# A change to a kernel

A Trainium2 kernel in raw Bass. Each change is traced through the code before it is run; then its result is given, and at the end why.

## The inputs

From the reference program:

~~~python
kernel_name = 'mk_hybrid_d1_jaxref_r4_6a0e86'
~~~

The reference program's inputs, by name, type and shape:

~~~text
L0_attn_a_x: float32 [4, 1024, 256]
L0_attn_a_w_qkv: float32 [768, 256]
L0_attn_a_w_gated: float32 [256, 256]
L0_attn_a_w_proj: float32 [256, 256]
L0_attn_a_gn_weight: float32 [256]
L0_attn_a_gn_bias: float32 [256]
L0_attn_b_time_maa_x: float32 [256]
L0_attn_b_time_maa_wkvrg: float32 [5, 256]
L0_attn_b_tm_w1: float32 [256, 160]
L0_attn_b_tm_w2: float32 [5, 32, 256]
L0_attn_b_time_decay: float32 [256]
L0_attn_b_td_w1: float32 [256, 64]
L0_attn_b_td_w2: float32 [64, 256]
L0_attn_b_time_faaaa: float32 [16, 16]
L0_attn_b_Wr: float32 [256, 256]
L0_attn_b_Wk: float32 [256, 256]
L0_attn_b_Wv: float32 [256, 256]
L0_attn_b_Wg: float32 [256, 256]
L0_attn_b_Wo: float32 [256, 256]
L0_attn_b_ln_w: float32 [256]
L0_attn_b_ln_b: float32 [256]
L0_ffn_Wg: float32 [8, 256]
L0_ffn_bg: float32 [8]
L0_ffn_w1: float32 [8, 512, 256]
L0_ffn_w2: float32 [8, 256, 256]
~~~

## The kernel

This version passes the check below. Parts that the changes do not touch are left out, as marked.

~~~python
from contextlib import ExitStack
import concourse.bass as bass
from concourse import mybir
ALU = mybir.AluOpType
ACT = mybir.ActivationFunctionType
F32 = mybir.dt.float32
BF16 = mybir.dt.bfloat16
AX = mybir.AxisListType.X
P = 128
C = 256
KT = C // P
B, T = 4, 1024
TILES = B * T // P
TPB = T // P
# ... lines 15 to 24 left out
EARLY_XT, EARLY_LOGITS, EARLY_ROWS = 6, 4, 3
# ... lines 26 to 28 left out
def early_logits(home):
    at = EARLY_XT * UNROLL * C
    return home[:, at:at + TILES * NE].rearrange("p (i e) -> p i e", e=NE)
# ... lines 32 to 36 left out
def moments(dve, stats, scratch, mean, vare, step, first, n):
# ... lines 38 to 40 left out
    dve.tensor_tensor(apart, even[:, :, 1], odd[:, :, 1], ALU.subtract).then_inc(step, 1)
# ... lines 42 to 59 left out
def retention(nc, held, semaphores, d, x, x_loaded, x_stats, w_split, home, ident, in_room, w1, w1_loaded, rows, xn_rows, xn_stored, weight, router, gate_consts):
    with ExitStack() as ctx:
        PAIR = 2 * HD
        BUFFERS = 3
        def sb(name, shape, dt=F32):
            if name in in_room:
                return in_room[name]
            return ctx.enter_context(nc.sbuf_tensor("ret_" + name, shape, dt))
# ... lines 68 to 213 left out
        PAIRS = TPB // 2
# ... lines 215 to 228 left out
        def pairs_through(step):
            return sum(b * TPB + at <= step for b in range(B - 1) for at in PROJECTED_AT)
        def gn_read_through(step):
            reads = [(b * TPB + TPB + t, b * GN_STEPS + n) for b in range(B - 1) for t, n in ((3, 3), (4, 9))]
            return max([n for at, n in reads if at <= step], default=0)
        def projected_in(step):
            return [(b, pair) for b in range(B - 1) for pair, at in enumerate(PROJECTED_AT) if b * TPB + at == step]
        with nc.Block() as block:
# ... lines 237 to 288 left out
            def _(pool):
# ... lines 290 to 304 left out
                def x_low(i):
                    pool.wait_ge(xnt_high_ready, i + 1)
                    pool.wait_ge(xnt_ready, i + 1)
                    pool.tensor_tensor(one_pass(xnt_low[:, i % 4, :, :]), xnt[:, i % 2, :, :], xnt_high[:, i % 4, :, :],
                                       ALU.subtract).then_inc(xnt_low_ready, 1)
# ... lines 310 to 328 left out
                def gn_factors(b):
# ... lines 330 to 336 left out
                    pool.tensor_tensor(gn_shift[:], gn_b[:], gn_shift[:], ALU.subtract).then_inc(gn_factors_ready, 1)
                def split_low(n):
                    pool.wait_ge(w_high_ready, n + 1)
                    pool.tensor_tensor(one_pass(w_low[:, n % 2, :]), w_raw[:, n % 2, :], w_high[:, n % 2, :],
                                       ALU.subtract).then_inc(w_low_ready, 1)
                def split_weights_low():
                    pool.wait_ge(qkv_high_ready, 3)
                    pool.tensor_tensor(one_pass(gate_low[:]), w_gate[:], gate_high[:], ALU.subtract).then_inc(qkv_low_ready, 1)
                    pool.tensor_tensor(one_pass(qk_low[:]), w_qk[:], qk_high[:], ALU.subtract).then_inc(qkv_low_ready, 1)
                    pool.tensor_tensor(one_pass(v_low[:]), w_v[:], v_high[:], ALU.subtract).then_inc(qkv_low_ready, 1)
# ... lines 347 to 386 left out
            def _(act):
                def split_weights_high():
                    act.wait_ge(first_consts_loaded, 16 * len(first_consts))
                    act.wait_ge(early_consts_loaded, 16 * len(early_consts))
                    act.activation(one_pass(gate_high[:]), w_gate[:], ACT.Copy).then_inc(qkv_high_ready, 1)
                    act.activation(one_pass(qk_high[:]), w_qk[:], ACT.Copy).then_inc(qkv_high_ready, 1)
                    act.activation(one_pass(v_high[:]), w_v[:], ACT.Copy).then_inc(qkv_high_ready, 1)
                def x_transposed(i):
                    act.wait_ge(xt_in_psum, i + 1)
                    act.activation(one_pass(xnt_high[:, i % 4, :, :]), ps_xt.rearrange("p (k t) -> p k t", k=KT), ACT.Copy) \
                        .then_inc(xnt_high_ready, 1)
                    act.activation(xnt[:, i % 2, :, :], ps_xt.rearrange("p (k t) -> p k t", k=KT), ACT.Copy) \
# ... lines 399 to 408 left out
                def spread_q(i):
# ... lines 410 to 412 left out
                    for h in range(2):
                        act.activation(q_par[:, i % 2, :, h, :], qkt[:, i % 2, 0:KT, :], ACT.Copy, scale=par_of[:, h:h + 1]) \
                            .then_inc(q_par_ready, 1)
                def y_out(i):
                    b, t = step_of(i)
                    act.wait_ge(y_in_psum, i + 1)
                    act.activation(yt[:, b % 2, :, t * P:(t + 1) * P], ps_y.rearrange("p (k t) -> p k t", k=KT),
                                   ACT.Copy).then_inc(yt_ready, 1)
                def v_out(i):
                    act.wait_ge(v_in_psum, i + 1)
                    act.activation(v[:, i % BUFFERS, :], ps_v, ACT.Copy).then_inc(v_ready, 1)
                    for k in range(KT):
                        pairs = v_heads[:, i % BUFFERS, k * HPT:(k + 1) * HPT, :]
                        own = bass.AP(pairs.tensor, pairs.offset, [pairs.ap[0], [4 * HD, HPT // 2], [3 * HD, 2], [1, HD]])
                        act.activation(own, ps_v[:, k * P:(k + 1) * P].rearrange("p (n two e) -> p n two e", two=2, e=HD),
                                       ACT.Copy).then_inc(v_ready, 1)
# ... lines 429 to 432 left out
                def qk_out(i):
                    act.wait_ge(qkt_in_psum, i + 1)
                    act.activation(qkt[:, i % 2, :, :], ps_qkt[:].rearrange("p (j t) -> p j t", j=4),
                                   ACT.Copy).then_inc(qkt_ready, 1)
                def split_high(n):
# ... lines 438 to 440 left out
                    act.activation(one_pass(w_high[:, n % 2, :]), w_raw[:, n % 2, :], ACT.Copy).then_inc(w_high_ready, 1)
                def normed(b, n):
                    act.wait_ge(gn_factors_ready, (b + 1) * GN_FACTORS)
                    if b > 0:
                        act.wait_ge(out_in_psum, b * PAIRS)
# ... lines 446 to 477 left out
                def take_xt(n):
                    act.wait_ge(early_xt_in_psum, n + 1)
                    act.activation(early_xt[n], early_bank[n], ACT.Copy).then_inc(early_xt_by_act, 1)
# ... lines 481 to 493 left out
                act.activation(logits_t, ps_qk[:], ACT.Copy).then_inc(early_logits_t_ready, 1)
# ... lines 495 to 497 left out
            def _(pe):
# ... lines 499 to 622 left out
                def projection(b, pair, into):
                    pe.wait_ge(gated_ready, b * 4 + (2 if pair < PAIRS // 2 else 4))
# ... lines 625 to 666 left out
                def early_transposes(n):
                    pe.wait_ge(x_added, (B - 1) * PAIRS)
# ... lines 669 to 699 left out
                for pair in range(PAIRS):
# ... lines 701 to 712 left out
            def _(dve):
# ... lines 714 to 731 left out
                def norm_first():
                    dve.wait_ge(first_rstd, 1)
                    for i in range(FIRST):
                        dve.tensor_scalar(xn[:, i, :], x[:, i, :], mean[:, 0, i:i + 1], rstd[:, 0, i:i + 1],
                                          ALU.subtract, ALU.mult).then_inc(xn_ready, 1)
# ... lines 737 to 748 left out
                def mask(i):
# ... lines 750 to 752 left out
                    dve.tensor_tensor(probs[:].rearrange("p g k h t -> p (g k h) t"),
                                      score[:].rearrange("p g (h t) -> p (g h) t", t=P),
                                      causal[:].unsqueeze(1).to_broadcast([P, NH, P]), ALU.mult).then_inc(probs_ready, 1)
                def add_state(i):
# ... lines 757 to 762 left out
                    dve.tensor_tensor(into[:], ps_state.rearrange("p (k e) -> p k e", k=KT),
                                      same_in_pair[:].unsqueeze(1).to_broadcast([P, KT, PAIR]), ALU.mult) \
# ... lines 765 to 780 left out
                def gn_variance(b):
                    dve.wait_ge(gn_step, b * GN_STEPS + 3)
                    dve.tensor_tensor(gn_dev[:], parts[:, :, :, 1], gn_mean[:].unsqueeze(2).to_broadcast([P, KT, 4]),
                                      ALU.subtract).then_inc(gn_step, 1)
# ... lines 785 to 802 left out
                def add_out(b, pair, source):
                    dve.wait_ge(out_in_psum, b * PAIRS + pair + 1)
                    two = x[:, b * TPB + 2 * pair:b * TPB + 2 * pair + 2, :]
                    dve.tensor_tensor(two, two, source.rearrange("p (n c) -> p n c", n=2), ALU.add).then_inc(x_added, 1)
                def stats_of_out(b, pair):
                    dve.wait_ge(x_added, b * PAIRS + pair + 1)
# ... lines 809 to 851 left out
                def centre_router():
                    dve.wait_ge(router_means_in_psum, 1)
                    dve.tensor_tensor(router[:], router_raw[:, 0:KT * 32].rearrange("p (k c) -> p k c", k=KT),
                                      ps_qk[:, 0:32].unsqueeze(1).to_broadcast([P, KT, 32]), ALU.subtract).then_inc(router_ready, 1)
# ... lines 856 to 874 left out
                for pair in range(PAIRS):
# ... lines 876 to 880 left out
NE = 8
DIGIT = (NE - 1).bit_length()
FF = 256
TOPK = 2
TOKENS = TILES * P
NTILES = TOPK * TILES + NE - 1
PADDED = -(-NTILES // UNROLL) * UNROLL
# ... lines 888 to 895 left out
SPILL = TOPK * TOKENS
Y_ROWS = SPILL + NTILES * P
BEST_STEPS = 5
SECOND_STEPS = 8
def scaled_logits(dve, logits, rstd, bank, h, i):
    return dve.tensor_tensor(logits[:, i:i + UNROLL, :], bank.rearrange("p (j r) -> p j r", j=UNROLL)[:, :, 32 * h:32 * h + NE],
                             rstd[:, i:i + UNROLL].unsqueeze(2).to_broadcast([P, UNROLL, NE]), ALU.mult)
def choose_best(dve, gate_consts, logits, hits, first, top, best, part, logits_ready, ready_before, step, done_before):
    (TOP, EQ, RANK, BEST, _) = range(done_before + 1, done_before + BEST_STEPS + 1)
    n = part.stop - part.start
    ranks = gate_consts[:, NE:2 * NE].unsqueeze(1).to_broadcast([P, n, NE])
    def of_part(ap):
        return ap.unsqueeze(2).to_broadcast([P, n, NE])
    dve.tensor_tensor(logits[:, part, :], logits[:, part, :], gate_consts[:, 0:NE].unsqueeze(1).to_broadcast([P, n, NE]), ALU.add) \
# ... lines 910 to 920 left out
def choose_second(dve, gate_consts, logits, hits, rest, first, second, top, best, gap, chosen, part, step, done_before):
    (REST, TOP, EQ, RANK, BEST, SECOND, _, _) = range(done_before + 1, done_before + SECOND_STEPS + 1)
    n = part.stop - part.start
    ranks = gate_consts[:, NE:2 * NE].unsqueeze(1).to_broadcast([P, n, NE])
    def of_part(ap):
        return ap.unsqueeze(2).to_broadcast([P, n, NE])
# ... lines 927 to 937 left out
    dve.tensor_tensor(gap[:, part], top[:, 1, part], top[:, 0, part], ALU.subtract).then_inc(step, 1)
    dve.wait_ge(step, SECOND)
    dve.tensor_tensor(chosen[:, part, :], first[:, part, :], second[:, part, :], ALU.add).then_inc(step, 1)
ROUTE_TILES = (("logits", TILES * NE), ("first", TILES * NE), ("second", TILES * NE), ("hits", TILES * NE), ("rest", TILES * NE),
               ("chosen", TILES * NE // 2), ("gap", TILES), ("top", TOPK * TILES), ("best", TOPK * TILES), ("mean", TILES), ("vare", TILES),
               ("rstd", TILES), ("scratch", 3 * TILES), ("expo", TILES))
def route_views(home):
    at, views = REC_COLUMNS, {}
    for n, columns in ROUTE_TILES:
        views[n] = home[:, at:at + columns]
        at += columns
# ... lines 949 to 952 left out
    for n in ("top", "best"):
        views[n] = views[n].rearrange("p (s i) -> p s i", s=TOPK)
    for n, at in (("both", TILES * NE), ("spare", 3 * TILES * NE)):
        views[n] = home[:, REC_COLUMNS + at:REC_COLUMNS + at + TOPK * TILES * NE].rearrange("p (s i e) -> p s i e", s=TOPK, e=NE)
    views["scratch"] = views["scratch"].rearrange("p (n i) -> p n i", n=3)
    return views
def experts(nc, held, semaphores, used, d, x, ln_stats, w_split, name, xn_rows, y_rows, xs_loaded, ys_stored, home, weight, rec_loaded, first_rows, ident, w_gate, gate_consts, w1, w2, w1_loaded, rows, xn_stored, out=None):
    with ExitStack() as ctx:
        def sb(n, shape, dt=F32):
            return ctx.enter_context(nc.sbuf_tensor(f"{name}_{n}", shape, dt))
        def ps(n, shape):
            return ctx.enter_context(nc.psum_tensor(f"{name}_{n}", shape, F32))
        def sem(n):
            semaphores.append(held.enter_context(nc.semaphore(f"{name}_{n}")))
            return semaphores[-1]
        CHOICES = TOPK * TILES
        PAIRS_MOST = 9
        E_COLUMNS = 2 * FF
        X_PLACES = 2
        constants = sb("constants", [P, width(F_ROUTE)])
# ... lines 973 to 984 stand in the diff
            mean, vare, rstd, scratch, top, best, gap, chosen = (views[n] for n in ("mean", "vare", "rstd", "scratch", "top", "best", "gap",
                                                                                    "chosen"))
        else:
            scratch = sb("scratch", [P, 3, TILES])
            mean = sb("mean", [P, TILES])
            vare = sb("vare", [P, TILES])
            rstd = weight[:, 0, :]
            top = sb("top", [P, TOPK, TILES])
            best = sb("best", [P, TOPK, TILES])
            gap = sb("gap", [P, TILES])
            chosen = sb("chosen", [P, NE, TILES], BF16)[:].rearrange("p e i -> p i e")
        offset = sb("offset", [P, TILES]) if ROUTED else weight[:, 1, :]
        silu_idle = sb("silu_idle", [P, 1])
        odds = sb("odds", [P, TILES])
        total = sb("total", [P, TILES])
        running = sb("running", [P, NE * TILES], BF16)
        slot = sb("slot", [P, TILES, NE])
        over = sb("over", [P, NE, TILES])
        tiles_of = sb("tiles_of", [P, NE])
# ... lines 1004 to 1013 stand in the diff
        joined = sb("joined", [P, NTILES])
        joined_bits = joined[:].bitcast(mybir.dt.uint32)
        partition_i = sb("partition_i", [P, NTILES], mybir.dt.uint32)
        number_i = sb("number_i", [P, NTILES], mybir.dt.uint32)
        spill_at = sb("spill_at", [P, NTILES])
        y_at = sb("y_at", [P, NTILES])
        second_y_at = sb("second_y_at", [P, NTILES])
        from_row = sb("from_row", [P, NTILES], mybir.dt.uint32)
        to_row = sb("to_row", [P, NTILES], mybir.dt.uint32)
        passed = sb("passed", [P, NTILES, NE])
        expert_f = sb("expert_f", [P, BEHIND + PADDED + 1])
        experts_f = sb("experts_f", [P, PADDED // UNROLL])
        experts_of = sb("experts_of", [P, PADDED // UNROLL], mybir.dt.int32)
        if ROUTED:
            last_rows = sb("last_rows", [P, UNROLL, C])
        with ExitStack() as routing:
            if ROUTED:
                logits, both, spare = (views[n] for n in ("logits", "both", "spare"))
            else:
                logits = early_logits(home)
                both, spare = (routing.enter_context(nc.sbuf_tensor(f"{name}_{n}", [P, TOPK, TILES, NE], F32)) for n in ("both", "spare"))
# ... lines 1035 to 1042 left out
            with ExitStack() as stage:
                at_row = home[:, 0:CHOICES * P // 2].bitcast(BF16).rearrange("p (i t two) -> p i t two", t=P, two=2)
                number = stage_sb("number", [P, 2, CHOICES // 2, NTILES, 2], BF16)
                in_its_tile = number[:, 1]
# ... lines 1047 to 1052 left out
        if out is not None:
            BACK = TOPK * UNROLL * C
            back = [ap.rearrange("p (s u c) -> p s u c", s=TOPK, u=UNROLL)
# ... lines 1056 to 1062 left out
        table_ready = sem("table_ready")
# ... lines 1064 to 1103 left out
        def moves_of(n):
            return slice(0 if 0 <= n + X_AHEAD < NTILES else 1, 2 if 0 <= n - ACT_LAG < NTILES else 1)
        def moved_in_bank(n):
            return ps_t[:, n % 2, :].rearrange("p (m k t) -> p m k t", m=2, k=KT)[:, moves_of(n)]
        def moves_through(n):
            return n + X_AHEAD + 1
        STEPS = TILES // UNROLL
        ROUNDS = STEPS // 4
        TURNS = PADDED // UNROLL
        HERE_FROM = ROUTED or EARLY_XT
        GROUPS = 4
        FOURS = CHOICES // 4
        PAIRS = (4, 12, 12, 4)
        PAIRS_AT = (0, 4, 16, 28, CHOICES // 2)
        HERE = 1 if ROUTED else ROUNDS
# ... lines 1119 to 1128 stand in the diff
                def store_rows(n):
                    sp.wait_ge(xn_ready, n - (ROUTED or EARLY_ROWS) + 1)
                    sp.dma_start(xn_rows.rearrange("(i p) c -> p i c", p=P)[:, n * UNROLL:(n + 1) * UNROLL, :],
                                 xn_of[n]).then_inc(xn_stored, 16)
                sp.dma_start(constants[:], d["f_route"]).then_inc(consts_loaded, 16)
                for tile, array in first_loads[EARLY_PIECES:]:
                    sp.dma_start(tile, array).then_inc(w1_loaded, 16)
                if ROUTED:
                    for tile, array in second_loads[:2]:
                        sp.dma_start(tile, array).then_inc(w2_loaded, 16)
                    store_rows(ROUTED)
                    for tile, array in second_loads[2:]:
                        sp.dma_start(tile, array).then_inc(w2_loaded, 16)
                else:
                    for n in range(EARLY_ROWS, STEPS):
# ... lines 1144 to 1154 left out
                for u in range(SLOTS):
                    sp.wait_ge(ys_stored[u], 16 * len(range(u, NTILES, SLOTS)))
# ... lines 1157 to 1166 left out
                if out is not None:
                    for n in range(STEPS):
                        if n >= BACKS:
                            store_out(n - BACKS)
                        for s in range(TOPK):
# ... lines 1172 to 1177 left out
                    for h in range(BACKS):
                        sp.wait_ge(back_loaded[h], 16 * TOPK * len(range(h, STEPS, BACKS)))
# ... lines 1180 to 1182 left out
            def _(pool):
# ... lines 1184 to 1198 left out
                pool.wait_ge(route_step, FROM_ROW)
                pool.wait_ge(xn_stored, 16 * STEPS if not ROUTED else 16)
                for n in range(NTILES + SCATTER_LAG):
                    if n < NTILES:
# ... lines 1203 to 1213 left out
                                                ys[:, m % SLOTS, :], None).then_inc(ys_stored[m % SLOTS], 16)
            @block.scalar
            def _(act):
                def take_logits(n):
                    columns = slice(0, P if ROUTED else UNROLL * P)
                    act.wait_ge(logits_t_in_psum, n + 1)
                    if n >= 1:
                        act.wait_ge(logits_in_psum, n)
                    act.activation(logits_t[:, columns], ps_l[:, columns], ACT.Copy).then_inc(logits_t_ready, 1)
                def norm(n):
                    for j in range(UNROLL):
                        i = n * UNROLL + j
                        op = act.activation(xn_of[n][:, j, :], x[:, i, :], ACT.Identity, bias=offset[:, i:i + 1], scale=rstd[:, i:i + 1])
                    op.then_inc(xn_ready, 1)
                def casts():
# ... lines 1229 to 1234 stand in the diff
                    act.activation(odds[:], gap[:], ACT.Exp).then_inc(odds_ready, 1)
                    act.wait_ge(odds_ready, 1)
                    act.activation(silu_idle[:], odds[:, 0:1], ACT.Silu)
                if ROUTED:
                    for k in range(KT):
                        act.wait_ge(xt_in_psum, k + 1)
                        act.activation(xt[:, 0, k, :], ps_xt[0][:, k, :], ACT.Copy).then_inc(xt_ready, 1)
                    take_logits(0)
                    act.wait_ge(ln_offset, 2)
                    norm(ROUTED)
                    casts()
                    shares()
                else:
                    for n in range(2):
                        act.wait_ge(xt_in_psum, n + 1)
                        act.activation(xt[:, n, :, :], ps_xt[n], ACT.Copy).then_inc(xt_ready, 1)
# ... lines 1251 to 1257 left out
                for g in range(GROUPS):
                    act.wait_ge(tiles_marked, g + 1)
                    for four in range(PAIRS_AT[g] // 2, PAIRS_AT[g + 1] // 2):
                        two_pairs = slice(2 * four, 2 * four + 2)
                        act.activation(number[:, 0, two_pairs, :, :], in_its_tile[:, two_pairs, :, :], ACT.Copy,
                                       scale=value[:, four:four + 1]).then_inc(choice_numbers, 1)
# ... lines 1264 to 1270 left out
                def move_high(n):
                    act.wait_ge(moved_in_psum, moves_through(n))
                    act.activation(one_pass(moved[:, n % 3, 0, moves_of(n)]), moved_in_bank(n), ACT.Copy).then_inc(moved_high, 1)
                def turn_of_loop(turn):
                    for n in range(turn * UNROLL, min((turn + 1) * UNROLL, NTILES)):
# ... lines 1276 to 1281 left out
                for n in range(NTILES, NTILES + ACT_LAG):
                    move_high(n)
                act.wait_ge(route_step, SHARE2)
                for n in range(STEPS if out is not None else 0):
                    act.wait_ge(back_loaded[n % BACKS], (n // BACKS + 1) * 16 * TOPK)
                    for j in range(UNROLL):
                        returned = back[n % BACKS][:, 1, j, :]
                        act.activation(returned, returned, ACT.Copy,
                                       scale=weight[:, 1, n * UNROLL + j:n * UNROLL + j + 1]).then_inc(weighted, 1)
            @block.tensor
            def _(pe):
# ... lines 1293 to 1337 left out
                pe.wait_ge(route_step, CHOSEN_ALL)
                through = running[:].rearrange("p (e i) -> p e i", e=NE)
                before = ps_a[:, 0:NE * TILES].rearrange("p (e i) -> p e i", e=NE)
                pe.matmul(ps_a[:, 0:NE * TILES], tri[:], chosen.rearrange("p i e -> p (e i)"), start=True, stop=False)
# ... lines 1342 to 1345 left out
                for g in range(GROUPS):
                    pe.wait_ge(rows_marked, g + 1)
                    for pair in range(PAIRS_AT[g], PAIRS_AT[g + 1]):
                        pe.wait_ge(choice_numbers, pair // 2 + 1)
                        for j in range(2):
                            place_of_four = 2 * (pair % 2) + j
                            mm = pe.matmul(ps_o[:, 0, place_of_four * NTILES:(place_of_four + 1) * NTILES],
                                           at_row[:, pair, :, j], number[:, 0, pair, :, j],
                                           start=(pair + j == 0), stop=(pair == CHOICES // 2 - 1 and j == 1))
                mm.then_inc(choices_in_psum, 1)
                def move(n):
# ... lines 1357 to 1363 left out
                    if x_tile < NTILES:
# ... lines 1365 to 1394 left out
                def turn_of_loop(turn):
                    packed = experts_at(turn)
                    for n in range(turn * UNROLL, min((turn + 1) * UNROLL, NTILES)):
# ... lines 1398 to 1402 left out
                        if n + 1 < NTILES:
                            offset[n + 1] = expert(packed, BEHIND + n % UNROLL + 1)
                            hidden(n + 1, offset[n + 1])
                    if turn == TURNS - 1:
                        for n in range(NTILES - LAG, NTILES):
                            if n + LAG < NTILES + ACT_LAG:
                                move(n + LAG)
                            output(n, n % UNROLL, offset[n])
                pe.wait_ge(route_step, FROM_ROW)
# ... lines 1412 to 1423 left out
            def _(dve):
                def done(op):
                    op.then_inc(route_step, 1)
                def after(step):
                    dve.wait_ge(route_step, step)
                def each(ap):
                    return ap.unsqueeze(2).to_broadcast([P, TILES, NE])
# ... lines 1431 to 1446 left out
                def choose(n):
                    half = slice(n * TILES // ROUNDS, (n + 1) * TILES // ROUNDS)
                    best_of(half, n, n * CHOSEN)
                    after(n * CHOSEN + BEST_STEPS)
                    second_of(half, n * CHOSEN + BEST_STEPS)
                def choose_last():
# ... lines 1453 to 1455 left out
                    after(SECOND_STEPS + BEST_STEPS)
# ... lines 1457 to 1464 left out
                    choose(0)
                    scale()
                    dve.wait_ge(logits_scaled, 1)
                    choose(1)
                after(CHOSEN_ALL)
                dve.wait_ge(constants_ready, 6)
                done(dve.tensor_tensor_scan(running[:], goes_on[:], chosen.rearrange("p i e -> p (e i)"), 0.0, ALU.mult, ALU.add))
                dve.wait_ge(counts_in_psum, 1)
                dve.wait_ge(consts_loaded, CONSTS)
                done(dve.tensor_tensor(over[:], ps_l[:, 0:NE].unsqueeze(2).to_broadcast([P, NE, TILES]),
                                       fills[:].unsqueeze(1).to_broadcast([P, NE, TILES]), ALU.is_gt))
                after(OVER)
                done(dve.tensor_reduce(tiles_of[:], over[:], AX, ALU.add))
                after(TILES_OF)
                done(dve.tensor_tensor_scan(tiles_end[:], ones_row[:], tiles_of[:], 0.0, ALU.mult, ALU.add))
# ... lines 1480 to 1486 stand in the diff
                after(PLACED)
                done(dve.tensor_tensor(spare[:], slot[:].unsqueeze(1).to_broadcast([P, TOPK, TILES, NE]), both[:], ALU.mult))
# ... lines 1489 to 1515 stand in the diff
                    if g + 1 < GROUPS:
                        mark_tiles(g + 1)
                    mark_rows(g)
                dve.wait_ge(choices_in_psum, 1)
                sums = ps_o[:, 0, 0:4 * NTILES].rearrange("p (h u t) -> p h u t", h=2, u=2)
                done(dve.tensor_scalar(doubled[:], sums[:, :, 1, :], 2.0, None, ALU.mult))
                after(DOUBLED)
                done(dve.tensor_tensor(halves[:], doubled[:], sums[:, :, 0, :], ALU.add))
                after(HALVES)
                done(dve.scalar_tensor_tensor(joined[:], halves[:, 1, :], 4.0, halves[:, 0, :], ALU.mult, ALU.add))
                after(JOINED)
                done(dve.tensor_scalar(from_row[:], joined_bits, 16, TOKENS - 1, ALU.logical_shift_right, ALU.bitwise_and))
                done(dve.tensor_tensor(passed[:], tiles_end[:].unsqueeze(1).to_broadcast([P, NTILES, NE]),
                                       count_f[:, 0:NTILES].unsqueeze(2).to_broadcast([P, NTILES, NE]), ALU.is_le))
                after(PASSED)
                numbers = expert_f[:, BEHIND:BEHIND + NTILES]
                done(dve.tensor_reduce(numbers, passed[:], AX, ALU.add))
                after(EXPERT)
                done(dve.tensor_scalar(numbers, numbers, float(NE - 1), None, ALU.min))
                after(CLAMP)
                for n, k in enumerate(reversed(range(PACKS))):
# ... lines 1537 to 1539 left out
                    else:
                        dve.wait_ge(packing, n)
                        dve.scalar_tensor_tensor(experts_f[:], experts_f[:], float(NE), digits, ALU.mult, ALU.add) \
                            .then_inc(packing, 1)
                dve.wait_ge(packing, PACKS)
                done(dve.tensor_copy(experts_of[:], experts_f[:]))
                def rows_of_results():
                    done(dve.tensor_scalar(partition_i[:], joined_bits, 16, P - 1, ALU.logical_shift_right, ALU.bitwise_and))
                    done(dve.tensor_scalar(number_i[:], joined_bits, 23, CHOICES - 1, ALU.logical_shift_right, ALU.bitwise_and))
                    done(dve.scalar_tensor_tensor(spill_at[:], joined[:], 0.0, spill[:], ALU.is_equal, ALU.mult))
                    after(NUMBER)
                    done(dve.scalar_tensor_tensor(y_at[:], partition_i[:], float(TILES), number_i[:], ALU.mult, ALU.add))
                    done(dve.tensor_scalar(second_y_at[:], number_i[:], TILES - 0.5, float(TOKENS - TILES), ALU.is_gt, ALU.mult))
                    after(SECOND_Y_AT)
                    done(dve.tensor_tensor(y_at[:], y_at[:], second_y_at[:], ALU.add))
                    after(Y_SUM)
                    done(dve.tensor_tensor(to_row[:], y_at[:], spill_at[:], ALU.add))
                def shares_of_choices():
# ... lines 1558 to 1560 left out
                    done(dve.tensor_scalar(total[:], odds[:], 1.0, None, ALU.add))
                    after(SUM)
                    done(dve.reciprocal(weight[:, 0, :], total[:]))
                    after(SHARE)
                    done(dve.tensor_tensor(weight[:, 1, :], weight[:, 0, :], odds[:], ALU.mult))
# ... lines 1566 to 1569 left out
                def move_low(n):
                    dve.wait_ge(moved_high, moves_through(n))
                    dve.tensor_tensor(one_pass(moved[:, n % 3, 1, moves_of(n)]), moved_in_bank(n), moved[:, n % 3, 0, moves_of(n)],
                                      ALU.subtract).then_inc(moved_ready, 1)
# ... lines 1574 to 1578 left out
                def turn_of_loop(turn):
                    for n in range(turn * UNROLL, min((turn + 1) * UNROLL, NTILES)):
# ... lines 1581 to 1592 left out
                for n in range(NTILES - LAG, NTILES):
                    if n + LAG < NTILES + ACT_LAG:
                        move_low(n + LAG)
                    y_out(n, n % UNROLL)
                for n in range(STEPS if out is not None else 0):
                    dve.wait_ge(back_loaded[n % BACKS], (n // BACKS + 1) * 16 * TOPK)
                    if n == 0:
                        dve.wait_ge(route_step, SHARE)
                    for j in range(UNROLL):
                        i = n * UNROLL + j
                        dve.scalar_tensor_tensor(x[:, i, :], back[n % BACKS][:, 0, j, :], weight[:, 0, i:i + 1], x[:, i, :],
                                                 ALU.mult, ALU.add).then_inc(x_added, 1)
                    four = slice(n * UNROLL, (n + 1) * UNROLL)
                    dve.wait_ge(weighted, (n + 1) * UNROLL)
                    dve.wait_ge(x_added, n * (UNROLL + 1) + UNROLL)
                    dve.tensor_tensor(x[:, four, :], x[:, four, :], back[n % BACKS][:, 1, :, :], ALU.add).then_inc(x_added, 1)
# ... lines 1609 to 1615 stand in the diff
B_SHAPES = (("same_head", P), ("one_of", 4), ("earlier", 64), ("same_in_pair", 2 * HD), ("head_mean", P))
def width(constants):
    return sum(columns for _, columns in constants)
REC_COLUMNS = width(B_WEIGHTS + B_SHAPES)
HOME = REC_COLUMNS + TOPK * 4 * C + 8
def returned_rows(home):
    return [home[:, REC_COLUMNS + s * 4 * C:REC_COLUMNS + (s + 1) * 4 * C].rearrange("p (i c) -> p i c", i=4) for s in range(TOPK)]
def columns_of(constants):
    return {n: slice(width(constants[:i]), width(constants[:i + 1])) for i, (n, _) in enumerate(constants)}
NMIX = 5
LORA = 32
LORA_D = 64
TC = 512
CT = TC // P
CPB = T // TC
# ... lines 1631 to 1638 left out
def recurrence(nc, held, semaphores, used, d, x, x_stats, y_rows, home, weight, rec_loaded, first_rows, ident, xn_rows, w_gate, gate_consts, in_room, w1, w_split, w1_loaded, name="rec"):
    with ExitStack() as ctx:
# ... lines 1641 to 1647 left out
        def sb(n, shape, dt=F32):
            if n in in_room:
                return in_room[n]
            return ctx.enter_context(nc.sbuf_tensor(f"{name}_{n}", shape, dt))
# ... lines 1652 to 1656 left out
        at = columns_of(B_WEIGHTS + B_SHAPES)
        def const(n):
            return home[:, at[n]]
# ... lines 1660 to 1666 left out
        tm_w2_g = home[0:2 * LORA, at["b_tm_w2_g"]]
# ... lines 1668 to 1820 left out
        def of_blocks(ap, n):
            return ap.unsqueeze(2).to_broadcast([P, ap.shape[1], n])
# ... lines 1823 to 1826 left out
        with nc.Block() as block:
# ... lines 1828 to 1941 left out
            def _(act):
# ... lines 1943 to 1950 left out
                def tokens(c):
# ... lines 1952 to 1957 left out
                    act.activation(xnt[:, :, 0:1], last, ACT.Copy).then_inc(first_column, 1)
                    act.wait_ge(first_column, c + 1)
                    act.wait_ge(xt_in_psum, c + 1)
                    act.activation(xnt[:, :, 1:TC + 1].rearrange("p k (i t) -> p i k t", i=2),
                                   even[:].rearrange("p i (k t) -> p i k t", k=KT), ACT.Copy).then_inc(xnt_ready, 1)
# ... lines 1963 to 1980 left out
                def k_out(c):
                    act.wait_ge(k_in_psum, (c + 1) * KT)
                    act.activation(k[:], even[:], ACT.Copy).then_inc(k_ready, 1)
                def r_out(c):
                    act.wait_ge(r_in_psum, (c + 1) * KT)
                    act.activation(r[:], even[:], ACT.Copy).then_inc(r_ready, 1)
                def v_out(c):
                    act.wait_ge(v_in_psum, c + 1)
                    act.activation(v[:].rearrange("p i c -> p (i c)"), odd_columns, ACT.Copy).then_inc(v_ready, 1)
                def v_heads_out(c):
                    act.wait_ge(v_ready, c * 2 + 1)
                    act.activation(own_columns(v_flat, 0, CT * NH),
                                   v[:].rearrange("p i (n two e) -> p (i n) two e", two=2, e=HD), ACT.Copy).then_inc(v_ready, 1)
                def vt_out(c):
                    act.wait_ge(vt_in_psum, c + 1)
                    act.activation(vt[:].rearrange("p k (h t) -> p (k h) t", h=2), core[:, :, 0:Y0], ACT.Copy).then_inc(vt_ready, 1)
# ... lines 1997 to 2014 left out
                def copy(c, into, source):
                    act.activation(into, source, ACT.Copy).then_inc(k_copied, 1)
# ... lines 2017 to 2032 left out
                def parted(into, source):
                    for e in range(HEADS):
                        act.activation(into(e), source, ACT.Copy, scale=one_of[:, e:e + 1]).then_inc(r_parted, 1)
# ... lines 2036 to 2044 left out
                def mult_out(c):
# ... lines 2046 to 2050 left out
                    act.activation(s_mult[:, :, :, 1:SPC + 1], w[64][:].unsqueeze(2).to_broadcast([P, KT, PAIR, SPC]), ACT.Copy) \
                        .then_inc(s_mult_ready, 1)
                def k_rows_out(c):
                    if c >= 1:
                        act.wait_ge(gated, c * KT)
                    for h in range(2):
                        act.wait_ge(k_rows_in_psum, c * 2 + h + 1)
                        act.activation(silu_g[:, h, :], even[:, h, :], ACT.Copy).then_inc(k_rows_ready, 1)
                def y_raw(c, i):
# ... lines 2060 to 2065 left out
                    act.activation(y[:, :, i * P:(i + 1) * P].rearrange("p k (h t) -> p h k t", h=2),
                                   core[:, :, own].rearrange("p (h k) t -> p h k t", k=KT), ACT.Copy).then_inc(y_out, 1)
                def take_xt(c):
# ... lines 2069 to 2072 left out
                    act.activation(early_xt[c], early_bank[c][:], ACT.Copy).then_inc(early_xt_ready, 1)
                def take_logits(n):
# ... lines 2075 to 2079 left out
                    act.activation(hidden_d[rows, :], bank[rows, 0, :], ACT.Copy).then_inc(early_logits_t_ready, 1)
# ... lines 2081 to 2547 left out
            def _(dve):
                def step(op):
                    op.then_inc(chain, 1)
                def after(c, position):
                    dve.wait_ge(chain, c * CHAIN + position)
                def decay_product(c, n):
                    if n == 1:
                        dve.wait_ge(decay_ready, c + 1)
                    else:
                        after(c, {2: W2, 4: W4, 8: W8, 16: W16, 32: W32}[n])
# ... lines 2558 to 2572 left out
                def to_twos(c):
                    after(c, NEAR_1)
# ... lines 2575 to 2579 left out
                    after(c, K2)
                    step(dve.tensor_tensor(pairs[:, :, 0:1], fours(r)[:, :, 2:3], fours(k)[:, :, 0:1], ALU.mult))
                    after(c, R2)
                    step(dve.tensor_tensor(pairs[:, :, 1:3], fours(r)[:, :, 3:4].to_broadcast([P, KT * FOURS, 2]),
# ... lines 2584 to 2589 left out
                def to_fours(c):
                    after(c, NEAR_3)
                    raise_k(c, 2, blocks(k, 2)[:, :, 0, :], blocks(k, 2)[:, :, 0, :])
                    raise_r(c, 2)
                def k_to_eights(c):
                    after(c, K4)
# ... lines 2596 to 2598 left out
                def k_to_twelves(c):
                    after(c, K8)
# ... lines 2601 to 2610 left out
                def r_to_sixteens(c):
                    after(c, R8)
                    raise_r(c, 8)
                k_32_first = k_32[:].rearrange("p k b i -> p (k b) i")
                def k_to_32(c):
                    after(c, W16)
# ... lines 2617 to 2622 left out
                def k_to_64(c):
                    after(c, K32)
# ... lines 2625 to 2629 left out
                def r_to_64(c):
                    after(c, R32)
# ... lines 2632 to 2641 left out
                def times_v_23(c):
# ... lines 2643 to 2645 left out
                    dve.tensor_tensor(near_23[:, :, :, 0:2], sums[:, :, :, 0:2], of_four[:, :, :, 0:1].to_broadcast([P, KT, FOURS, 2]),
# ... lines 2647 to 2649 left out
                def token_shift(c):
# ... lines 2651 to 2653 left out
                    dve.tensor_tensor(sx[:], xnt[:, :, 0:TC], xnt[:, :, 1:TC + 1], ALU.subtract).then_inc(sx_ready, 1)
# ... lines 2655 to 2690 left out
                def mask(c, i):
# ... lines 2692 to 2696 left out
                    dve.tensor_tensor(probs[:, i % 2, :, :, :], core[:, :, 0:Y0].rearrange("p g (h t) -> p g h t", t=SUB),
                                      earlier[:].unsqueeze(1).unsqueeze(1).to_broadcast([P, GROUPS, HEADS, SUB]), ALU.mult) \
                        .then_inc(probs_ready, 1)
                def additions_out(c):
                    dve.wait_ge(u_in_psum, c + 1)
                    dve.wait_ge(carried, c + 1)
                    for h in range(2):
                        dve.tensor_tensor(s_add[:, :, :, 1 + h:SPC + 1:2],
                                          core[:, KT * h:KT * (h + 1), U0:U0 + CT * PAIR].rearrange("p k (i e) -> p k e i", e=PAIR),
                                          same_in_pair[:].unsqueeze(1).unsqueeze(3).to_broadcast([P, KT, PAIR, CT]), ALU.mult) \
# ... lines 2707 to 2750 left out
                def early_norm(c):
# ... lines 2752 to 2755 left out
                    for j in range(CT):
                        i = c * CT + j
                        op = dve.tensor_scalar(early_xn[c][:, j, :], x[:, i, :], r_of["mean"][:, i:i + 1], r_of["rstd"][:, i:i + 1],
                                               ALU.subtract, ALU.mult)
# ... lines 2760 to 2822 left out
                def centre_values():
# ... lines 2824 to 2827 left out
                    dve.scalar_tensor_tensor(heads, w_v_means[:].unsqueeze(2).to_broadcast([P, KT * NH, HD]), -1.0 / HD, heads,
# ... lines 2829 to 2934 left out
def _shape_constants():
    import numpy as np
    f = np.float32
    half = np.arange(0, HD, 2, dtype=f)
    inv_freq = (f(1.0) / f(10000.0) ** (half / f(HD))).astype(f)
    t = np.arange(T, dtype=f)
    freqs = np.repeat((t[:, None] * inv_freq[None, :]).astype(f), 2, axis=1)
    scale_vec = (half + f(0.4 * HD)) / f(1.4 * HD)
    power = (t - T // 2) / f(512.0)
    scale = np.repeat(scale_vec[None, :].astype(np.float64) ** power[:, None], 2, axis=1)
    cos, sin = np.cos(freqs).astype(np.float64), np.sin(freqs).astype(np.float64)
    sin[:, 0::2] *= -1.0
    gamma = (f(1.0) - f(2.0) ** (f(-5.0) - np.arange(NH, dtype=f))).astype(np.float64)
    decay = gamma[None, :, None] ** np.arange(T, dtype=np.float64)[:, None, None]
    both = []
    for wave in (cos, sin):
        q = decay * (wave * scale)[:, None, :] * HD ** -0.5
        k = (wave / scale)[:, None, :] / decay
        table = np.concatenate([q.reshape(T, C), k.reshape(T, C)], axis=1)
        both.append(np.ascontiguousarray(table.reshape(TPB, P, 2 * C).transpose(1, 0, 2)).astype(f))
    i = np.arange(P)
    head = i // HD
    same = (head[:, None] == head[None, :]).astype(f)
    out = {
        "rope_cos": both[0], "rope_sin": both[1], "ident": np.eye(P, dtype=f),
        "causal": (i[None, :] >= i[:, None]).astype(f),
        "par_of": (head[:, None] % 2 == np.arange(2)[None, :]).astype(f),
        "one_of": (head[:, None] % 4 == np.arange(4)[None, :]).astype(f),
        "same_in_pair": (head[:, None] % 2 == np.arange(2 * HD)[None, :] // HD).astype(f),
        "head_mean": (same / f(HD)).astype(f),
        "same_head": same,
        "earlier": (i[:, None] % 64 // 4 < np.arange(64)[None, :] // 4).astype(f),
# ... lines 2967 to 2969 left out
def _packed(constants, arrays):
    import numpy as np
    parts = [np.asarray(arrays[n]).reshape(arrays[n].shape[0], columns) for n, columns in constants]
    return np.concatenate([np.concatenate([a, np.zeros((P - a.shape[0], a.shape[1]), a.dtype)]) for a in parts], axis=1)
def _laid_out(i):
    import numpy as np
    i = {k: np.asarray(v) for k, v in i.items()}
# ... lines 2977 to 2984 left out
    out = {
# ... lines 2986 to 2989 left out
        "f_w_gate": np.tile(rows(i["L0_ffn_Wg"].T), 32 // NE), "f_b_gate": np.broadcast_to(i["L0_ffn_bg"], (P, NE)),
# ... lines 2991 to 2995 left out
        "b_tm_w2": b["tm_w2"][maps[:-1]].reshape(-1, C), "b_tm_w2_g": np.tile(b["tm_w2"][maps[-1]], (2, 1)),
        "b_decay": column(b["time_decay"]), "b_td_w1": np.tile(rows(b["td_w1"]), 2),
        "b_td_w2": np.tile(b["td_w2"], (2, 1)),
        "b_bonus": column(b["time_faaaa"].reshape(-1)),
        "b_w_r": rows(b["Wr"]), "b_w_k": rows(b["Wk"]),
        "b_w_v": rows(b["Wv"]), "b_w_g": rows(b["Wg"]), "b_w_o": rows(b["Wo"]),
        "b_ln_w": column(b["ln_w"]), "b_ln_b": column(b["ln_b"]),
    }
    out["f_gate"] = _packed(F_GATE, out)
    out["b_weights"] = _packed(B_WEIGHTS, out)
    alone = [n for n in out if n not in [c for c, _ in F_GATE + B_WEIGHTS]]
    return {k: np.ascontiguousarray(out[k]) for k in alone}
def _route_constants():
    import numpy as np
    f = np.float32
    i = np.arange(P)
    out = {
        "tri": (i[:, None] < i[None, :]).astype(f),
# ... lines 3014 to 3019 stand in the diff
    return {"f_route": _packed(F_ROUTE, out)}
_NAMES = ["L0_attn_a_x", "L0_attn_a_w_qkv", "L0_attn_a_w_gated", "L0_attn_a_w_proj", "L0_attn_a_gn_weight",
          "L0_attn_a_gn_bias", "L0_attn_b_time_maa_x", "L0_attn_b_time_maa_wkvrg", "L0_attn_b_tm_w1",
          "L0_attn_b_tm_w2", "L0_attn_b_time_decay", "L0_attn_b_td_w1", "L0_attn_b_td_w2", "L0_attn_b_time_faaaa",
          "L0_attn_b_Wr", "L0_attn_b_Wk", "L0_attn_b_Wv", "L0_attn_b_Wg", "L0_attn_b_Wo", "L0_attn_b_ln_w",
          "L0_attn_b_ln_b", "L0_ffn_Wg", "L0_ffn_bg", "L0_ffn_w1", "L0_ffn_w2"]
def program(nc, d, out):
    xn_rows = nc.dram_tensor("xn_rows", (TOKENS, C), F32, kind="Internal").ap()
    y_rows = nc.dram_tensor("y_rows", (Y_ROWS, C), F32, kind="Internal").ap()
    w_split = nc.dram_tensor("w_split", (3 * KT, 2, P, 2 * SPLIT), F32, kind="Internal").ap()
    with ExitStack() as ctx:
        x = ctx.enter_context(nc.sbuf_tensor("x", [P, TILES, C], F32))
        x_loaded = ctx.enter_context(nc.semaphore("x_loaded"))
        moves = {layer: [[ctx.enter_context(nc.semaphore(f"{layer}_{n}{u}")) for u in range(SLOTS)]
                         for n in ("xs_loaded", "ys_stored")] for layer in ("ffn1", "ffn2")}
        x_stats = ctx.enter_context(nc.sbuf_tensor("x_stats", [P, TILES, 6], F32))
        weight = ctx.enter_context(nc.sbuf_tensor("weight", [P, TOPK, TILES], F32))
# ... lines 3037 to 3039 left out
        home = ctx.enter_context(nc.sbuf_tensor("home", [P, HOME], F32))
# ... lines 3041 to 3061 left out
def kernel(**inputs):
    import numpy as np
# ... lines 3064 to 3071 left out
    return np.ascontiguousarray(got.results[0]["out"].transpose(1, 0, 2)).reshape(B, T, C)
~~~

## The check

Each version is built for the chip and then run in the instruction-level simulator with its race detector on. The run must end, and the outputs must be finite and agree with the reference within bounds. A version can fail by a data race, a semaphore race, a deadlock, NaN or inf, wrong values, a read of memory that it has not written, or a refusal by the build. The simulator fills memory that was never written with NaN and refuses most reads of bytes that still belong to an earlier tile.

## Change 1, to the kernel above

~~~diff
--- before.py
+++ after.py
@@ -973,12 +973,14 @@
         at = columns_of(F_ROUTE)
         ROUTED = 0 if out is None else CHUNKS - 1
         tri_f = constants[:, at["tri"]]
+        row_f = constants[:, at["row"]]
         fills, count_f, value, spill = (constants[:, at[n]] for n in ("fills", "count", "value", "spill"))
         tri = sb("tri", [P, P], BF16)
         ones = sb("ones", [P, P], BF16)
         ones_row = sb("ones_row", [P, NE])
         goes_on = sb("goes_on", [P, NE * TILES])
         number_table = sb("number_table", [P, P, 2], BF16)
+        row_table = sb("row_table", [P, P, 2], BF16)
         expo = sb("expo", [P, TILES])
         if ROUTED:
             views = route_views(home)
@@ -1004,10 +1006,8 @@
         tiles_end = sb("tiles_end", [P, NE])
         row_of = sb("row_of", [P, NE])
         place = sb("place", [P, CHOICES])
-        place_i = sb("place_i", [P, CHOICES], mybir.dt.int32)
-        in_tile_i = sb("in_tile_i", [P, CHOICES], mybir.dt.int32)
+        rounded = sb("rounded", [P, CHOICES])
         in_tile = sb("in_tile", [P, CHOICES], BF16)
-        tile_row = sb("tile_row", [P, CHOICES])
         tile_of = sb("tile_of", [P, CHOICES], BF16)
         doubled = sb("doubled", [P, 2, NTILES])
         halves = sb("halves", [P, 2, NTILES])
@@ -1119,10 +1119,11 @@
         CHOSEN = BEST_STEPS + SECOND_STEPS
         CHOSEN_ALL = HERE * CHOSEN + (SECOND_STEPS if ROUTED else 0)
         CONSTS = 16
+        ROUNDS_TO_ONE = float(2 ** 23)
         (RUN, OVER, TILES_OF, TILES_END, ROW, SHIFT, PLACED, HITS, POSITIONS,
-         INTEGER, MASKED, IN_TILE, TILE_ROW, TILE_OF, DOUBLED, HALVES, JOINED, FROM_ROW,
+         ROUNDED, TILE_OF, IN_TILE, DOUBLED, HALVES, JOINED, FROM_ROW,
          PASSED, EXPERT, CLAMP, EXPERTS_OF, PARTITION, NUMBER, SPILL_AT, Y_AT, SECOND_Y_AT, Y_SUM, TO_ROW, SUM, SHARE,
-         SHARE2) = range(CHOSEN_ALL + 1, CHOSEN_ALL + 33)
+         SHARE2) = range(CHOSEN_ALL + 1, CHOSEN_ALL + 31)
         with nc.Block() as block:
             @block.sync
             def _(sp):
@@ -1229,6 +1230,8 @@
                     act.wait_ge(consts_loaded, CONSTS)
                     act.activation(tri[:], tri_f[:], ACT.Copy).then_inc(casts_ready, 1)
                     act.activation(number_table[:], count_f[:].unsqueeze(2).to_broadcast([P, P, 2]), ACT.Copy) \
+                        .then_inc(table_ready, 1)
+                    act.activation(row_table[:], row_f[:].unsqueeze(2).to_broadcast([P, P, 2]), ACT.Copy) \
                         .then_inc(table_ready, 1)
                 def shares():
                     act.wait_ge(route_step, CHOSEN_ALL - 1)
@@ -1480,7 +1483,7 @@
                 after(TILES_END)
                 done(dve.tensor_tensor(row_of[:], tiles_end[:], tiles_of[:], ALU.subtract))
                 after(ROW)
-                done(dve.tensor_scalar(row_of[:], row_of[:], float(P), None, ALU.mult))
+                done(dve.tensor_scalar(row_of[:], row_of[:], float(P), -(P - 1) / 2, ALU.mult, ALU.add))
                 after(SHIFT)
                 done(dve.tensor_tensor(slot[:], ps_a[:, 0:NE * TILES].rearrange("p (e i) -> p i e", e=NE),
                                        row_of[:].unsqueeze(1).to_broadcast([P, TILES, NE]), ALU.add))
@@ -1489,27 +1492,23 @@
                 after(HITS)
                 done(dve.tensor_reduce(place[:].rearrange("p (s i) -> p s i", s=TOPK), spare[:], AX, ALU.add))
                 after(POSITIONS)
-                done(dve.tensor_copy(place_i[:], place[:]))
-                after(INTEGER)
-                done(dve.tensor_scalar(in_tile_i[:], place_i[:], P - 1, None, ALU.bitwise_and))
-                after(MASKED)
-                done(dve.tensor_copy(in_tile[:], in_tile_i[:]))
+                done(dve.tensor_scalar(rounded[:], place[:], 1.0 / P, ROUNDS_TO_ONE, ALU.mult, ALU.add))
+                after(ROUNDED)
+                done(dve.tensor_scalar(tile_of[:], rounded[:], ROUNDS_TO_ONE, None, ALU.subtract))
+                after(TILE_OF)
+                done(dve.scalar_tensor_tensor(in_tile[:], tile_of[:], -float(P), place[:], ALU.mult, ALU.add))
                 after(IN_TILE)
-                done(dve.tensor_tensor(tile_row[:], place[:], in_tile[:], ALU.subtract))
-                after(TILE_ROW)
-                done(dve.tensor_scalar(tile_of[:], tile_row[:], 1.0 / P, None, ALU.mult))
-                after(TILE_OF)
-                dve.wait_ge(table_ready, 1)
+                dve.wait_ge(table_ready, 2)
                 def for_each(ap, g, n):
                     return ap.rearrange("p (i two) -> p i two", two=2)[:, PAIRS_AT[g]:PAIRS_AT[g + 1], :].unsqueeze(2) \
                         .to_broadcast([P, PAIRS[g], n, 2])
-                def table(g, n):
-                    return number_table[:, 0:n, :].unsqueeze(1).to_broadcast([P, PAIRS[g], n, 2])
+                def table(g, n, of):
+                    return of[:, 0:n, :].unsqueeze(1).to_broadcast([P, PAIRS[g], n, 2])
                 def mark_tiles(g):
-                    dve.tensor_tensor(in_its_tile[:, PAIRS_AT[g]:PAIRS_AT[g + 1], :, :], table(g, NTILES), for_each(tile_of[:], g, NTILES),
+                    dve.tensor_tensor(in_its_tile[:, PAIRS_AT[g]:PAIRS_AT[g + 1], :, :], table(g, NTILES, number_table), for_each(tile_of[:], g, NTILES),
                                       ALU.is_equal).then_inc(tiles_marked, 1)
                 def mark_rows(g):
-                    dve.tensor_tensor(at_row[:, PAIRS_AT[g]:PAIRS_AT[g + 1], :, :], table(g, P), for_each(in_tile[:], g, P),
+                    dve.tensor_tensor(at_row[:, PAIRS_AT[g]:PAIRS_AT[g + 1], :, :], table(g, P, row_table), for_each(in_tile[:], g, P),
                                       ALU.is_equal).then_inc(rows_marked, 1)
                 mark_tiles(0)
                 for g in range(GROUPS):
@@ -1609,7 +1608,7 @@
                 if out is not None:
                     dve.wait_ge(x_added, STEPS * (UNROLL + 1))
 F_GATE = (("f_w_gate", KT * 32), ("f_b_gate", NE))
-F_ROUTE = (("tri", P), ("rank_of", NE), ("fills", TILES), ("count", P), ("value", TOPK * TILES // 4), ("spill", NTILES))
+F_ROUTE = (("tri", P), ("rank_of", NE), ("fills", TILES), ("count", P), ("row", P), ("value", TOPK * TILES // 4), ("spill", NTILES))
 B_WEIGHTS = (("b_maa_x", KT), ("b_tm_w1", KT * 192), ("b_tm_w2", C), ("b_tm_w2_g", C), ("b_maa", 5 * KT), ("b_td_w1", KT * 128),
              ("b_td_w2", C), ("b_decay", KT), ("b_w_k", KT * C), ("b_w_r", KT * C), ("b_bonus", KT), ("b_w_v", KT * C),
              ("b_w_g", KT * C), ("b_ln_w", KT), ("b_ln_b", KT), ("b_w_o", KT * C))
@@ -3014,6 +3013,7 @@
         "rank_of": np.broadcast_to(NE - np.arange(NE, dtype=f), (P, NE)).copy(),
         "fills": np.broadcast_to(P * np.arange(TILES, dtype=f), (P, TILES)).copy(),
         "count": np.broadcast_to(np.arange(P, dtype=f), (P, P)).copy(),
+        "row": np.broadcast_to(np.arange(P, dtype=f) - (P - 1) / 2, (P, P)).astype(f),
         "value": np.ldexp(1 + np.arange(P)[:, None] / P, 4 * np.arange(TOPK * TILES // 4)[None, :] - 63).astype(f),
         "spill": (SPILL + np.arange(NTILES, dtype=f)[None, :] * P + np.arange(P, dtype=f)[:, None]).copy(),
     }
~~~

### Trace

1. The diff, hunk by hunk.
 - Setup: view `row_f` of `constants`; new SBUF tile `row_table` [P, P, 2] BF16, 512 bytes per partition.
 - Tiles: `place_i`, `in_tile_i`, `tile_row` go; `rounded` [P, CHOICES] F32 comes.
 - Step names: INTEGER, MASKED, TILE_ROW go, ROUNDED comes, TILE_OF precedes IN_TILE; the range ends at +31. `ROUNDS_TO_ONE` = 2^23.
 - ScalarE `casts()`: a second copy into `row_table`, a second increment of `table_ready`.
 - VectorE `row_of`: times P, now also minus 63.5.
 - VectorE place split: five steps become three, the wait on `table_ready` is 2, `table` takes its source, `mark_rows` compares with `row_table`.
 - `F_ROUTE` and the host arrays gain "row", P columns of i − 63.5.

2. Step numbering. Old names: 9 through POSITIONS, 9 through FROM_ROW, 13 through SHARE, and SHARE2: 32, matching +1 to +32. New names: 9, then ROUNDED, TILE_OF, IN_TILE, DOUBLED, HALVES, JOINED, FROM_ROW (7), then 13 and 1: 30, matching range(+1, +31). The printed `done` calls between POSITIONS and DOUBLED are three, in the order ROUNDED, TILE_OF, IN_TILE. No later wait is displaced.

3. Same-engine ordering. The Trainium skill's VectorE page warns that its DRAIN does not make a read-after-write safe without a semaphore. Do the new steps wait? `rounded` is read after `after(ROUNDED)`, `tile_of` after `after(TILE_OF)`, and both bf16 tiles by the marks after `after(IN_TILE)`, a higher count of the same in-order `route_step`. Each producer is covered.

4. `row_table`. Its source is `constants`, loaded whole by `sp.dma_start(constants[:], d["f_route"])`; `casts()` first does `act.wait_ge(consts_loaded, CONSTS)`. The two ScalarE copies each increment `table_ready`, and VectorE waits for 2, so both have completed before either table is read. `columns_of(F_ROUTE)` and `_packed` share the same tuple, so the inserted P columns shift "value" and "spill" alike on both sides.

5. Operands and space. `tensor_scalar` with two immediates and `scalar_tensor_tensor` with an immediate and two SBUF tensors are forms the kernel uses on this engine already. CHOICES = 64: the three removed tiles are 256 bytes each, `rounded` gives 256 back, and `row_table` plus the wider `constants` add 1024, so a net 512 bytes per layer. Small growth; the total cannot be formed from the printed lines.

6. bf16 exactness. Half-integers up to 63.5 are 127/2, seven significant bits, exact in bf16; tile numbers to NTILES − 1 = 64 + 7 − 1 = 70 are exact too. So equality against `row_table` and `number_table` is sound provided `tile_of` and `in_tile` hold the intended numbers.

7. Do they? `row_of` becomes 128·first_tile − 63.5; `slot` adds the count before the token; the one-hot product and sum give place = 128·t + r − 63.5, exact in fp32. Positions are zero-based: `tri` is strict (`i[:, None] < i[None, :]`), and the old mask `P - 1` with a count table from 0 needed that. Then place/128 = t + f with f = (r − 63.5)/128, between −0.496 and +0.496.

8. Middle trip: t = 5, r = 0. place = 576.5, place/128 = 4.504; adding 2^23 = 8388608 gives 8388612.504. fp32 numbers from 2^23 to 2^24 are 1 apart, so the result is 8388613 and `tile_of` = 5. `in_tile` = −640 + 576.5 = −63.5, row 0. Correct. With r = 127, 5.496 rounds to 5 and `in_tile` = 63.5. The last tile, t = 70, behaves the same.

9. First trip: t = 0, r = 0. place = −63.5, place/128 = −0.49609375. The sum is 8388607.50390625, below 2^23, where fp32 numbers are 0.5 apart. Does it still round to 8388608? The neighbours are 8388607.5 and 8388608, at distances 0.004 and 0.496, so it rounds to 8388607.5. The second step then gives `tile_of` = −0.5, not 0. The VectorE page states FP32 internal compute, and `rounded` is F32, so even a wider intermediate stores the same value.

10. How many choices? f below −0.25 rounds to −0.5: r = 31 gives −0.2539, so −0.5; r = 32 gives −0.2461, so 0. Rows 0 to 31 of tile 0 are wrong. The first expert with tokens always begins at tile 0, since `row_of` there is 0 before the shift, so with 8192 choices over 8 experts these rows are filled for practically any input.

11. Consequence. −0.5 equals no entry of `number_table`, so `in_its_tile` and `number` are all 0 for those choices. `in_tile` becomes 64 + r − 63.5 = r + 0.5, which marks rows 64 to 95, but multiplied by zero numbers it adds nothing. Rows 0 to 31 of tile 0 therefore receive a sum of 0: `joined` = 0, `from_row` = 0, and `spill_at` takes the spill address. Their expert output goes to spill rows.

12. The true rows of those 32 choices in `y_rows` are then written by no scatter in the first layer. `y_rows` is an Internal DRAM tensor, and no printed line fills it beforehand. The next stage, `recurrence`, is handed `y_rows`; its loading lines are left out. The second layer's `back` loads read every row below `SPILL`. Memory never written is filled with NaN, so a load of those rows meets NaN. Were the buffer zeroed or already filled, the outcome would be wrong values instead.

13. Weighing. Ordering, counts, tables and space close. The fault in step 9 is certain on every schedule: 2^23 plus a negative fraction leaves the binade with spacing 1, and 32 choices are lost. The first visible form is most likely NaN from unwritten rows of `y_rows`, with finite wrong values next and a flagged unwritten read third.

Verdict before the run: it produces NaN or inf (chance of passing: 4 in 100).

### Result

The version produced NaN or inf.

~~~text
NonfiniteError: y_rows has 3840 nan elements, 5.859375%
~~~

## Trying a fix

Step 9 found it: 2^23 plus a negative quotient leaves the spacing of 1. The 3840 NaN elements are 15 rows of C = 256 in `y_rows`, likely the part of the 32 unscattered rows covered by one load. A repair needs an offset with spacing 1 on both sides.

~~~diff
--- before.py
+++ after.py
@@ -1120,5 +1120,5 @@
         CHOSEN_ALL = HERE * CHOSEN + (SECOND_STEPS if ROUTED else 0)
         CONSTS = 16
-        ROUNDS_TO_ONE = float(2 ** 23)
+        ROUNDS_TO_ONE = float(3 * 2 ** 22)
         (RUN, OVER, TILES_OF, TILES_END, ROW, SHIFT, PLACED, HITS, POSITIONS,
          ROUNDED, TILE_OF, IN_TILE, DOUBLED, HALVES, JOINED, FROM_ROW,
~~~

With 12582912 every sum stays between 2^23 and 2^24, so −0.496 rounds to tile 0 and 70.496 to 70. Fractions never reach a half, and the subtraction is exact. `in_tile` then spans −63.5 to 63.5, matching `row_table`. Counts, waits and space stay as they were. The remaining risk is a fault in the second layer, which the NaN may have kept from being reached; steps 2 to 5 make that unlikely. Chance of passing: 95 in 100.

The patched version passed the check.

The run came to its end with finite outputs that agree with the reference, so no further fault that the check can see lay behind the NaN. The patch cures the fault and gives up neither an overlap nor a part of the change. In the message 3840 elements are 5.859375%, so it counts over 65536 elements, or 256 rows, and not over the whole of `y_rows`. That these belong to one load rests on left-out lines and stays likely. The patched version was not run on a chip.

## Why change 1 failed

The rule is fp32 arithmetic: adding a constant rounds to whole numbers only while the sum lies from 2^23 to 2^24. The Trainium skill's VectorE page gives FP32 internal compute. Before the change, places were non-negative whole numbers, split exactly by an int32 copy and a mask of `P - 1`, so no rounding arose. By the code a chip would lose the same choices and read rows that no scatter of that layer wrote (not run).

The trace in hindsight. The forecast before the run of change 1 was right. Step 9 decided it, by testing the first tile, where the sum falls below 2^23; step 8's middle tile holds but cannot show the fault, since its sums stay above 2^23. Steps 9 to 11 hold when recounted.

Step 12 rested on left-out lines for the loads of `y_rows` and for nothing filling it beforehand. The result settles the second doubt: NaN stood in `y_rows` itself. The message does not name the layer, and it counts fewer rows than the 32 choices; that the first layer's rows were meant is likely only. The message stops at `y_rows`, so a spread into `x` was not shown.

To carry over. When rounding is done by adding and subtracting a large fp32 constant, check both ends of the input range: at 2^23 a negative input drops the sum into a range with spacing 0.5, while 1.5 · 2^23 keeps spacing 1 on both sides for inputs of magnitude below 2^22.
